# A change to a kernel

A Trainium2 kernel in Tile for eight cores. Each change is traced through the code before it is run; then its result is given, and at the end why.

## The inputs

From the reference program:

~~~python
kernel_name = 'mk_audio_tower_d1_tok_audfeat768_r4_3706cc'
~~~

The reference program's inputs, by name, type and shape, before any split over the cores:

~~~text
x: bfloat16 [4, 750, 192]
L0_tok_W_in: bfloat16 [384, 192]
L0_tok_conv_w: bfloat16 [384, 1, 4]
L0_tok_conv_b: bfloat16 [384]
L0_tok_W_x: bfloat16 [384, 384]
L0_tok_W_z: bfloat16 [384, 384]
L0_tok_W_out: bfloat16 [192, 384]
L0_tok_gamma: bfloat16 [192]
L0_tok_beta: bfloat16 [192]
L0_attn_w_attn: bfloat16 [576, 192]
L0_attn_b_attn: bfloat16 [576]
L0_attn_w_proj: bfloat16 [192, 192]
L0_attn_b_proj: bfloat16 [192]
L0_ffn_Wqk: bfloat16 [192, 384]
L0_ffn_bqk: bfloat16 [384]
L0_ffn_Wv: bfloat16 [3, 192, 64]
L0_ffn_bv: bfloat16 [3, 64]
L0_ffn_conv_w: bfloat16 [64, 1, 3]
L0_ffn_conv_b: bfloat16 [64]
L0_ffn_glob: bfloat16 [4, 64]
L0_ffn_pos_bias: bfloat16 [64, 64]
L0_ffn_Wg1: bfloat16 [192, 32]
L0_ffn_bg1: bfloat16 [32]
L0_ffn_Wg2: bfloat16 [32, 3]
L0_ffn_bg2: bfloat16 [3]
L0_ffn_Wp: bfloat16 [192, 192]
L0_ffn_bp: bfloat16 [192]
~~~

## The kernel

This version passes the check below.

~~~python
import functools
import numpy as np
import ml_dtypes
import concourse.bass as bass
from concourse import mybir
from concourse.libnrt import (
    TRN2_NUM_CORES_PER_NODE as NODE,
    PhysicalAddress,
    get_dma_mask_from_physical,
    logical_to_physical_core_id,
)
from concourse.kernels.custom_comms.operand import DstId, remote_transfer
dt = mybir.dt
F32, BF16, F16 = dt.float32, dt.bfloat16, dt.float16
AF = mybir.ActivationFunctionType
OP = mybir.AluOpType
AX = mybir.AxisListType
ET = mybir.EngineType
P = "L0_tok_"
A = "L0_attn_"
M = "L0_ffn_"
GROUPS = [list(range(8))]
NS = 6
NT = 3
T_OUT = 749
NCOL = [64 + 128 * (2 * T + 1) for T in range(NT)]
HPT = [4, 2, 2]
C_ID0, C_ID5, C_DM, C_VM, C_VAL, C_HM, C_W = 0, 68, 136, 200, 328, 332, 338
ORDER = """
iw gx gz iw gx gz gx iw gz gx gz gx x0 gx gz x0 iw gz ow iw x2 ow x0 x2 x1 x0 x2 x1 c0 x2 c2 c0 x1 c2 g0 x1 g2
g0 cw y0 c1 g2 y0 c1 y2 aw n0 n0 aw n0 n0 y2 g1 n2 n0 n2 n0 n2 n2 aw n0 g1 n2 n0 n2 n0 aw aw y1 n2 aw aw y1 n2
aw n0 n2 n1 n0 n1 n0 n1 n1 q0 n2 n0 n1 n2 q0 n1 q0 q0 q0 n1 n2 n1 n2 q2 n1 q0 q0 q2 n1 m02 q2 q2 n1 m02 m01 q0
n1 q2 m02 n1 m01 q1 m01 m02 q2 m00 q1 q1 q1 q1 m00 m20 q1 q1 m20 m00 m01 m10 q1 m00 m11 m20 m10 p0 q2 p0 m11
m10 m10 q2 p0 m20 m10 m11 p0 p0 m20 m10 p0 m20 p0 p0 m12 p0 m20 p0 m12 m11 m20 m12 m11 m12 p0 m11 m12 p0 m21
p0 r0 m21 m12 r0 r0 m22 p1 m21 m21 p0 m22 w0 p1 k0 m21 m22 m21 k0 p1 k0 m21 p1 m22 k0 p1 m22 m21 p1 p1 m22 p1
p1 m22 p1 m22 p1 p2 p1 p2 p1 ga p2 ga r1 p2 ga r1 r1 p2 p1 ga k1 p2 ga w0 ga p2 w0 ga w1 p2 ga k1 p2 k1 ga w0
e10 p2 ga e00 k1 e10 p2 p2 ga p2 e00 r2 e10 gb r2 r2 ga ga e00 gb ga e00 p2 gb k2 ga w2 ga w2 ga w1 o0 gb o0
gb w2 o0 gb gb k2 w1 w2 o0 gb w1 e20 gb o0 gb e11 o0 e20 gb e10 o0 k2 e11 e20 o0 e20 gb k2 gb e21 e20 e11 gb
gb e11 gb e21 o1 gb e20 o1 e21 o1 e21 e21 o1 o1 e21 o1 o2 o1 fl o2 o1 fl o2 fl o2 fl fl o2 fl o2 o2 o2
"""
def input_shard_spec():
    return {"x": (("core_a", "core_b"), None, None)}
def _tables():
    t = np.zeros((2, 128, C_W), np.float32)
    one = np.zeros((2, 1, NS * 64), np.float32)
    i = np.arange(128)
    for c in range(2):
        id0 = np.eye(67, k=1 - c)
        t[c, :67, C_ID0 : C_ID0 + 67] = id0
        id5 = np.eye(67, k=-20 * c)
        t[c, :67, C_ID5 : C_ID5 + 67] = id5
        t[c, :64, C_DM : C_DM + 64] = i[:64, None] <= i[None, :64]
        t[c, 64:, C_DM : C_DM + 64] = c
        tok = 128 * (4 + i // 64) + 64 * c + i % 64
        t[c, :, C_VM : C_VM + 128] = (tok < T_OUT)[None]
        t[c, :, C_VAL] = c
        t[c, :, C_VAL + 1] = 1 - c
        t[c, np.arange(96), C_HM + np.arange(96) // 16] = 1
        s, k = np.divmod(np.arange(NS * 64), 64)
        one[c, 0] = (128 * s + 64 * c + k) < T_OUT
    neg = np.zeros((2, 128, 2, 128), np.float32)
    for c in range(2):
        for u in range(2):
            rows = slice(64 * u, 64 * u + 64)
            neg[c, rows, u + 1 :] = -1e30
            neg[c, rows, u, :64] = np.where(i[None, :64] <= i[:64, None], 0, -1e30)
            neg[c, rows, u, 64:] = 0 if c else -1e30
    sel = np.zeros((128, 12, 128), np.float32)
    sel[np.arange(12), np.arange(12)] = 1
    bf = ml_dtypes.bfloat16
    return t.astype(bf), one.astype(np.float16), neg.astype(bf), sel.astype(bf)
@functools.cache
def _phys(lg, node):
    return PhysicalAddress.from_phys(logical_to_physical_core_id(lg, node, trn_type="TRN2"))
def send_pair(cc, tc, sem, dst, src):
    for arm in tc.SwitchCoreId([ET.Pool], n=4 * NODE):
        peer = _phys(arm.logical ^ 1, arm.node_id_4 & 1)
        mask = get_dma_mask_from_physical(arm.pa.phys, peer.phys)
        cc.remote_dma_fused(
            [
                remote_transfer(
                    dst_ids=[DstId(rid=peer.rid, pnc=peer.pnc)],
                    dma_engine_mask=mask,
                    remote_sem=sem.sem,
                    src=src,
                    dst=dst,
                )
            ]
        )
        cc.wait_inc(sem, mask.bit_count(), acquire=[dst], expected_ns=1500)
def kernel(tc, ins, outs):
    nc = tc.nc
    out = outs[0]
    pe, act, dve, pool, sp = nc.tensor, nc.scalar, nc.vector, nc.gpsimd, nc.sync
    t_np, one_np, neg_np, sel_np = _tables()
    negtab = nc.inline_tensor(neg_np.reshape(2, 128, 256), name="neg_mask")
    seltab = nc.inline_tensor(sel_np.reshape(128, 12 * 128), name="selectors")
    tab = nc.inline_tensor(t_np, name="core_tables")
    onetab = nc.inline_tensor(one_np, name="valid_rows")
    idtab = nc.inline_tensor(np.eye(128).astype(ml_dtypes.bfloat16), name="identity")
    pid = nc.partition_id()
    par = pid % 2
    with (
        tc.sbuf_pool(name="w", bufs=1) as wp,
        tc.sbuf_pool(name="acts", bufs=1) as ap,
        tc.sbuf_pool(name="rot", bufs=4) as rp,
        tc.psum_pool(name="gen", bufs=3) as gp,
        tc.psum_pool(name="scr", bufs=2) as scp,
        tc.psum_pool(name="acc", bufs=1) as avp,
    ):
        def bank(shape, d=F32):
            return gp.tile(shape, d, name="bk", tag="bk")
        def big():
            return scp.tile([128, 2, 512], F32, name="sc", tag="sc")
        every = ap.tile([128, NT, 8, 192], BF16, name="every")
        zero = wp.tile([128, 512], BF16, name="zero")
        dve.memset(zero[:], 0.0)
        idt = wp.tile([128, 128], BF16, name="idt")
        act.dma_start(out=idt[:], in_=idtab[:, :])
        win = wp.tile([128, 3, 192], BF16, name="win")
        act.dma_start(out=win[:], in_=ins[P + "W_in"][:, :].rearrange("(p a) d -> p a d", a=3))
        cw = wp.tile([128, 3, 4], BF16, name="cw")
        pool.dma_start(out=cw[:], in_=ins[P + "conv_w"][:, :, :].rearrange("(p a) o k -> p a (o k)", a=3))
        x = ins["x"]
        xw = wp.tile([67, NS, 192], BF16, name="xw")
        sp.dma_start(out=xw[:, 0, :], in_=x[0, bass.ds(par * 63, 67), :])
        sp.dma_start(
            out=xw[:, 1:5, :], in_=x[0, bass.ds(par * 64 + 127, 512), :].rearrange("(s r) d -> r s d", r=128)[0:67]
        )
        sp.dma_start(out=xw[:, 5, :], in_=x[0, bass.ds(par * 44 + 639, 67), :])
        ct = wp.tile([128, C_W], BF16, name="ct")
        sp.dma_start(out=ct[:], in_=tab[bass.ds(par, 1), :, :].rearrange("a p w -> p (a w)"))
        wxz = wp.tile([128, 2, 3, 384], BF16, name="wxz")
        act.dma_start(out=wxz[:, 0], in_=ins[P + "W_x"][:, :].rearrange("(p a) d -> p a d", a=3))
        act.dma_start(out=wxz[:, 1], in_=ins[P + "W_z"][:, :].rearrange("(p a) d -> p a d", a=3))
        act.preload_act_table_set("silu_and_others")
        cb = wp.tile([128, 3], BF16, name="cb")
        pool.dma_start(out=cb[:], in_=ins[P + "conv_b"][:].rearrange("(p a) -> p a", a=3))
        wor = wp.tile([96, 2, 384], BF16, name="wor")
        pool.dma_start(out=wor[:], in_=ins[P + "W_out"][:, :].rearrange("(a p) d -> p a d", p=96))
        gam = wp.tile([128, 192], BF16, name="gam")
        pool.dma_start(out=gam[:], in_=ins[P + "gamma"][:].unsqueeze(0).to_broadcast([128, 192]))
        bet = wp.tile([128, 192], BF16, name="bet")
        pool.dma_start(out=bet[:], in_=ins[P + "beta"][:].unsqueeze(0).to_broadcast([128, 192]))
        war = wp.tile([96, 6, 192], BF16, name="war")
        sp.dma_start(out=war[:], in_=ins[A + "w_attn"][:, :].rearrange("(a p) d -> p a d", p=96))
        wqkv = wp.tile([128, 2, 3, 192], BF16, name="wqkv")
        dve.memset(wqkv[96:128], 0.0)
        sp.dma_start(
            out=wqkv[96:97, 1].rearrange("p a d -> p (a d)"), in_=ins[A + "b_attn"][:].unsqueeze(0)
        )
        wpr = wp.tile([96, 2, 192], BF16, name="wpr")
        sp.dma_start(out=wpr[:], in_=ins[A + "w_proj"][:, :].rearrange("(a p) d -> p a d", p=96))
        wpT = wp.tile([128, 2, 192], BF16, name="wpT")
        dve.memset(wpT[96:128], 0.0)
        sp.dma_start(out=wpT[96:97, 1, :], in_=ins[A + "b_proj"][:].unsqueeze(0))
        hk = ap.tile([128, NT, 2, 2, 2, 64], F16, name="hk")
        h2k = ap.tile([128, NT, 2, 2, 2, 64], F16, name="h2k")
        edge = ap.tile([128, 2, 2 * NS + 4], F16, name="edge")
        dve.memset(h2k[96:128], 0.0)
        dve.memset(hk[96:128], 0.0)
        pool.memset(hk[96:97], 1.0)
        pool.memset(edge[:], 0.0)
        sp.dma_start(
            out=h2k[96:97, :, 0, 1, :, :].rearrange("p t s k -> p t (s k)"),
            in_=onetab[bass.ds(par, 1), :, :].rearrange("a p (t k) -> (a p) t k", k=128),
        )
        def ldc(name, w, bias, width):
            t = wp.tile([128, 2, width], BF16, name=name)
            dve.memset(t[96:128], 0.0)
            sp.dma_start(out=t[0:96], in_=w[:, :].rearrange("(a p) d -> p a d", p=96))
            sp.dma_start(out=t[96:97, 1, :], in_=bias)
            return t
        wqk = ldc("wqk", ins[M + "Wqk"], ins[M + "bqk"][:].unsqueeze(0), 384)
        wv2 = wp.tile([128, 2, 192], BF16, name="wv2")
        dve.memset(wv2[96:128], 0.0)
        wvr = ins[M + "Wv"]
        for a in range(2):
            sp.dma_start(
                out=wv2[0:96, a].rearrange("p (e d) -> p e d", d=64),
                in_=wvr[:, 96 * a : 96 * a + 96, :].rearrange("e c d -> c e d"),
            )
        sp.dma_start(
            out=wv2[96:97, 1, :].rearrange("p (e d) -> p e d", d=64), in_=ins[M + "bv"][:, :].unsqueeze(0)
        )
        wg1 = ldc("wg1", ins[M + "Wg1"], ins[M + "bg1"][:].unsqueeze(0), 32)
        wg2 = wp.tile([33, 3], BF16, name="wg2")
        sp.dma_start(out=wg2[0:32, :], in_=ins[M + "Wg2"][:, :])
        sp.dma_start(out=wg2[32:33, :], in_=ins[M + "bg2"][:].unsqueeze(0))
        wpp = ldc("wpp", ins[M + "Wp"], ins[M + "bp"][:].unsqueeze(0), 192)
        cwb = wp.tile([97, 64, 3], BF16, name="cwb")
        sp.dma_start(
            out=cwb[:].rearrange("p a b -> p (a b)"),
            in_=ins[M + "conv_w"][:, :, :].rearrange("a b c -> (a b c)").unsqueeze(0).to_broadcast([97, 192]),
        )
        cb0 = wp.tile([64, 1], BF16, name="cb0")
        sp.dma_start(out=cb0[:], in_=ins[M + "conv_b"][:].unsqueeze(1))
        cbf = wp.tile([128, 3], F32, name="cbf")
        pool.tensor_copy(cbf[:], cb[:])
        neg = wp.tile([128, 2], F32, name="neg")
        dve.memset(neg[:, 0:1], -0.5)
        dve.memset(neg[:, 1:2], 0.5)
        diag = wp.tile([128, 3, 4, 128], BF16, name="diag")
        for a in range(3):
            dve.tensor_tensor(
                diag[:, a],
                idt[:].unsqueeze(1).to_broadcast([128, 4, 128]),
                cw[:, a, :].unsqueeze(2).to_broadcast([128, 4, 128]),
                op=OP.mult,
            )
        id16 = wp.tile([128, 128], F16, name="id16")
        pool.tensor_copy(id16[:], idt[:])
        valf = wp.tile([128, 2], F32, name="valf")
        pool.tensor_copy(valf[:], ct[:, C_VAL : C_VAL + 2])
        cb0f = wp.tile([64, 1], F32, name="cb0f")
        pool.tensor_copy(cb0f[:], cb0[:])
        dmk = ct[:, C_DM : C_DM + 64]
        NPR = 3
        prob = [[ap.tile([128, HPT[T], 64 + NCOL[T]], BF16, name=f"pr{T}_{i}") for i in range(NPR)] for T in range(NT)]
        for T in range(NT):
            for i in range(NPR):
                pool.memset(prob[T][i][:, :, 0:64], 0.0)
        pr_n = [0] * NT
        vA = ap.tile([128, NS, 12, 17], BF16, name="vA")
        pool.memset(vA[:, :, :, 16:17], 1.0)
        v2 = ap.tile([128, NS, 3, 65], BF16, name="v2")
        pool.memset(v2[:, :, :, 64:65], 1.0)
        yT = [ap.tile([128, 2, 128], F16, name=f"yT{T}") for T in range(NT)]
        cT = [ap.tile([128, 2, 128], F16, name=f"cT{T}") for T in range(NT)]
        for t in yT + cT:
            pool.memset(t[96:128], 0.0)
            pool.memset(t[96:97, 1, :], 1.0)
        g1 = ap.tile([33, NT, 128], F16, name="g1")
        pool.memset(g1[32:33], 1.0)
        qz = ap.tile([128, NT, 2, 6, 128], BF16, name="qz")
        kT = ap.tile([128, 2, NS, 128], BF16, name="kT")
        dve.memset(kT[96:128], 0.0)
        qs = ap.tile([128, NT, 2, 128], BF16, name="qs")
        dve.memset(qs[96:128], 0.0)
        ND = 4
        prd = [ap.tile([128, 4, 256], BF16, name=f"prd{i}") for i in range(ND)]
        for t in prd:
            pool.memset(t[:, :, 0:64], 0.0)
        prd_n = [0]
        q2 = ap.tile([128, 3, NT, 128], BF16, name="q2")
        k2 = ap.tile([128, 2, NS, 128], BF16, name="k2")
        for t in (q2[64:128, 0], q2[0:64, 1], q2[64:128, 2], k2[64:128, 1]):
            pool.memset(t, 0.0)
        h = ap.tile([128, NT, 192], F32, name="h")
        h2 = ap.tile([128, NT, 192], F32, name="h2")
        we = ap.tile([128, NT, 3], F32, name="we")
        o = ap.tile([128, NT, 192], BF16, name="o")
        av = avp.tile([128, 2, 256], F32, name="av")
        rall = ap.tile([128, 15 * NT], F32, name="rall")
        pool.memset(every[:].rearrange("p t r d -> p (t r d)").bitcast(F32), 0.0)
        def warm(n):
            b = bank([128, 512])
            for _ in range(n):
                pe.matmul(b[:], zero[:, 0:128], zero[:], start=True, stop=True)
        winT = wp.tile([96, 2, 3, 128], BF16, name="winT")
        def in_weights():
            warm(11)
            yield
            for k in range(2):
                b = bank([96, 3, 128], BF16)
                for a in range(3):
                    pe.transpose(b[:, a, :], win[:, a, 96 * k : 96 * k + 96], idt[:])
                yield
                (dve.tensor_copy if k else act.copy)(winT[:, k], b[:])
                yield
        wT = wp.tile([128, 2, 3, 3, 128], BF16, name="wT")
        woT = wp.tile([128, 3, 192], BF16, name="woT")
        def gate_weights(w):
            for e in range(3):
                b = bank([128, 3, 128], BF16)
                for a in range(3):
                    pe.transpose(b[:, a, :], wxz[:, w, a, e:384:3], idt[:])
                yield
                (act.copy if (e + w) % 2 else dve.tensor_copy)(wT[:, w, e], b[:])
                yield
        def out_weights():
            b = bank([128, 3, 192], BF16)
            for a in range(3):
                for d in range(2):
                    pe.transpose(b[:, a, 96 * d : 96 * d + 96], wor[:, d, a:384:3], idt[0:96, 0:96])
            yield
            dve.tensor_copy(woT[:], b[:])
            yield
        def attn_weights():
            for q in range(3):
                b = bank([96, 2, 192], BF16)
                for c in range(2):
                    for d in range(2):
                        pe.transpose(
                            b[:, c, 96 * d : 96 * d + 96], war[:, 2 * q + d, 96 * c : 96 * c + 96], idt[0:96, 0:96]
                        )
                yield
                act.copy(wqkv[0:96, :, q], b[:])
                yield
            b = bank([96, 2, 192], BF16)
            for c in range(2):
                for d in range(2):
                    pe.transpose(b[:, c, 96 * d : 96 * d + 96], wpr[:, d, 96 * c : 96 * c + 96], idt[0:96, 0:96])
            yield
            act.copy(wpT[0:96], b[:])
            yield
        cq = wp.tile([128, 2, 3, 64], BF16, name="cq")
        dve.memset(cq[96:128], 0.0)
        cwv = cwb[:].rearrange("p d k -> p k d")
        y_bank = {}
        xe_s, hT_s, sg_s = {}, {}, {}
        def stage1a(T):
            b = bank([96, 2, 2, 68], BF16)
            for u in range(2):
                s = 2 * T + u
                ident = {0: ct[0:67, C_ID0 : C_ID0 + 67], 5: ct[0:67, C_ID5 : C_ID5 + 67]}.get(s, idt[0:67, 0:67])
                for c in range(2):
                    pe.transpose(b[:, c, u, 0:67], xw[:, s, 96 * c : 96 * c + 96], ident)
            yield
            xT = rp.tile([96, 2, 2, 67], BF16, name="xT")
            dve.tensor_copy(xT[:], b[:, :, :, 0:67])
            yield
            b = bank([128, 3, 134])
            for a in range(3):
                for c in range(2):
                    pe.matmul(
                        b[:, a, :], winT[:, c, a, :], xT[:, c].rearrange("p u r -> p (u r)"), start=(c == 0), stop=(c == 1)
                    )
            yield
            xe = rp.tile([128, 3, 2, 67], F16, name="xe")
            act.copy(xe[:].rearrange("p a u r -> p a (u r)"), b[:])
            xe_s[T] = xe
            yield
        def conv(T):
            xe = xe_s[T]
            b = bank([128, 3, 2, 64])
            for a in range(3):
                for k in range(4):
                    pe.matmul(b[:, a], diag[:, a, k, :], xe[:, a, :, k : k + 64], start=(k == 0), stop=(k == 3))
            yield
            hT = rp.tile([128, 3, 128], F16, name="hT")
            for a in range(3):
                act.activation(hT[:, a, :], b[:, a].rearrange("p u r -> p (u r)"), AF.Silu, bias=cbf[:, a : a + 1])
            hT_s[T] = hT
            yield
        def gates(T):
            hT = hT_s[T]
            sc = big()
            for w in range(2):
                for a in range(3):
                    for e in range(3):
                        pe.matmul(
                            sc[:, w, 128 * a : 128 * a + 128], wT[:, w, e, a, :], hT[:, e, :], start=(e == 0), stop=(e == 2)
                        )
            yield
            sg = rp.tile([128, 2, 384], F16, name="sg")
            act.activation(sg[:], sc[:, :, 0:384], AF.Silu)
            sg_s[T] = sg
            yield
        def mixer_out(T):
            sg = sg_s[T]
            g = rp.tile([128, 384], F16, name="g")
            dve.tensor_tensor(g[:], sg[:, 0], sg[:, 1], op=OP.mult)
            yield
            y = bank([128, 192])
            for a in range(3):
                pe.matmul(y[:], g[:, 128 * a : 128 * a + 128], woT[:, a, :], start=(a == 0), stop=(a == 2))
            y_bank[T] = y
            yield
        def stats(src):
            st = rp.tile([128, 6], F32, name="st")
            mv = rp.tile([128, 2], F32, name="mv")
            dve.bn_stats(st[:], src)
            yield
            dve.bn_aggr(mv[:], st[:])
            yield
            return mv
        def pow_(o_, a_, e):
            pool.tensor_tensor(o_, a_, neg[:, 0:1] if e < 0 else neg[:, 1:2], op=OP.pow)
        def layer_norm(src, T, dst, valid):
            mv = yield from stats(src)
            rs = rp.tile([128, 1], F32, name="rs")
            pool.tensor_scalar(rs[:], mv[:, 1:2], 1e-5, None, op0=OP.add)
            pow_(rs[:], rs[:], -0.5)
            yield
            hn = rp.tile([128, 192], F16, name="hn")
            dve.tensor_scalar(hn[:], src, mv[:, 0:1], rs[:], op0=OP.subtract, op1=OP.mult)
            yield
            b = bank([96, 2, 2, 64], F16)
            for c in range(2):
                pe.transpose(b[:, c].rearrange("p u r -> p (u r)"), hn[:, 96 * c : 96 * c + 96], id16[:])
            yield
            if valid:
                vm = ct[0:96, C_VM : C_VM + 128].rearrange("p (u r) -> p u r", r=64)
                dve.tensor_tensor(dst, b[:], vm.unsqueeze(1).to_broadcast([96, 2, 2, 64]), op=OP.mult)
            else:
                dve.tensor_copy(dst, b[:])
            yield
        def tok_norm(T):
            y = y_bank[T]
            mv = yield from stats(y[:])
            sd = rp.tile([128, 1], F32, name="sd")
            pow_(sd[:], mv[:, 1:2], 0.5)
            pool.tensor_scalar(sd[:], sd[:], float(np.sqrt(192.0 / 191.0)), 1e-6, op0=OP.mult, op1=OP.add)
            yield
            yn = rp.tile([128, 192], F32, name="yn")
            dve.scalar_tensor_tensor(yn[:], y[:], mv[:, 0:1], gam[:], op0=OP.subtract, op1=OP.mult)
            yield
            ri = rp.tile([128, 1], F32, name="ri")
            dve.reciprocal(ri[:], sd[:])
            yield
            dve.scalar_tensor_tensor(h[:, T, :], yn[:], ri[:], bet[:], op0=OP.mult, op1=OP.add)
            yield
            yield from layer_norm(h[:, T, :], T, hk[0:96, T, 0], False)
        def exchange1(cc, T):
            fl = lambda half: hk[0:96, T, half].rearrange("p c u r -> p (c u r)")
            send_pair(cc, tc, cc.sems[T], fl(1), fl(0))
            yield
        def exchange2(cc, T, sem):
            fl = lambda half: h2k[0:97, T, half].rearrange("p c u r -> p (c u r)")
            send_pair(cc, tc, cc.sems[sem + T], fl(1), fl(0))
            yield
            e4 = edge[:, :, 2 + 4 * T : 6 + 4 * T].rearrange("p c (u e) -> p c u e", e=2)
            pool.tensor_copy(e4, h2k[:, T, 1, :, :, 0:64:63])
            yield
        def lin(o_, w, src, cs):
            pe.matmul(o_, w[:, 0, cs], src[:, 0], start=True, stop=False)
            pe.matmul(o_, w[:, 1, cs], src[:, 1], start=False, stop=True)
        def qkv(T):
            s = slice(2 * T, 2 * T + 2)
            own, both = hk[:, T, 0], hk[:, T].rearrange("p h c u r -> p c u h r")
            b = bank([96, 2, 2, 64])
            for g_ in range(2):
                lin(b[:, g_], wqkv[:, :, 0], own, slice(96 * g_, 96 * g_ + 96))
            yield
            act.copy(qs[0:96, T], b[:].rearrange("p t u r -> p t (u r)"))
            yield
            hm = ct[:, C_HM : C_HM + 6].unsqueeze(2).to_broadcast([128, 6, 128])
            for g_, eng in enumerate((dve, pool)):
                eng.tensor_tensor(qz[:, T, g_], qs[:, T, g_].unsqueeze(1).to_broadcast([128, 6, 128]), hm, op=OP.mult)
                yield
            b = bank([96, 2, 256])
            for g_ in range(2):
                lin(
                    b[:, g_].rearrange("p (s h r) -> p s h r", s=2, h=2),
                    wqkv[:, :, 1],
                    both,
                    slice(96 * g_, 96 * g_ + 96),
                )
            yield
            (act.copy if T == 0 else dve.tensor_copy)(kT[0:96, :, s, :], b[:].rearrange("p t (s k) -> p t s k", s=2))
            yield
            b = bank([128, 2, 192])
            for u in range(2):
                for half in range(2):
                    rows, ks = slice(64 * half, 64 * half + 64), hk[:, T, half, :, u]
                    pe.matmul(b[rows, u], ks[:, 0], wqkv[:, 0, 2], start=True, stop=False)
                    pe.matmul(b[rows, u], ks[:, 1], wqkv[:, 1, 2], start=False, stop=True)
            yield
            dve.tensor_copy(vA[:, s, :, 0:16], b[:].rearrange("p s (h d) -> p s h d", d=16))
            yield
        def places(T):
            return [(2 * T + 1, 0), (2 * T, 64)] + [(j, 192 + 128 * j) for j in range(2 * T)]
        def attend(T, ops, scale, dst, v, mask_eng, stride=512):
            n = len(ops)
            pl = places(T)
            pr = prob[T][pr_n[T] % NPR]
            pr_n[T] += 1
            for part in [pl] if T < 2 else [pl[:3], pl[3:]]:
                c_lo, c_hi = part[0][1], part[-1][1] + 128
                sc = big()
                flat = sc[:].rearrange("p a b -> p (a b)")
                for j, c0 in part:
                    for i, (kf, q) in enumerate(ops):
                        base = stride * i + c0 - c_lo
                        if j == 2 * T + 1:
                            pe.matmul(flat[:, base : base + 64], kf(j), q[:, 64:128], start=True, stop=True)
                        else:
                            pe.matmul(flat[:, base : base + 128], kf(j), q, start=True, stop=True)
                w = c_hi - c_lo
                yield
                src = flat.rearrange("p (h w) -> p h w", w=stride)[:, 0:n, 0:w]
                act.activation(pr[:, 0:n, 64 + c_lo : 64 + c_hi], src, AF.Exp, scale=scale)
                yield
                if c_lo == 0:
                    seg = pr[:, 0:n, 64:192].rearrange("p h (u r) -> p h u r", r=64)
                    mask_eng.tensor_tensor(
                        seg, seg, dmk.unsqueeze(1).unsqueeze(1).to_broadcast([128, n, 2, 64]), op=OP.mult
                    )
                    yield
            for i in range(n):
                order = pl[2:] + [pl[1], pl[0]]
                for m, (j, c0) in enumerate(order):
                    c = 0 if j == 2 * T + 1 else 64 + c0
                    pe.matmul(dst(i), pr[:, i, c : c + 128], v(i, j), start=(m == 0), stop=(m == len(order) - 1))
            yield
        def heads4(T, u):
            pd = prd[prd_n[0] % ND]
            prd_n[0] += 1
            sc = big()
            view = sc[:].rearrange("p a (h w) -> p a h w", w=256)
            for a in range(2):
                g_, r_ = divmod(4 * u + 2 * a, 6)
                qq = qz[:, T, g_, r_ : r_ + 2]
                pe.matmul(view[:, a, :, 0:64], kT[:, g_, 2 * T + 1], qq[:, :, 64:128], start=True, stop=True)
                pe.matmul(view[:, a, :, 64:192], kT[:, g_, 2 * T], qq, start=True, stop=True)
            yield
            act.activation(
                pd[:, :, 64:256], sc[:].rearrange("p a (h w) -> p (a h) w", w=256)[:, :, 0:192], AF.Exp, scale=0.25
            )
            yield
            seg = pd[:, :, 64:192].rearrange("p h (u r) -> p h u r", r=64)
            dve.tensor_tensor(seg, seg, dmk.unsqueeze(1).unsqueeze(1).to_broadcast([128, 4, 2, 64]), op=OP.mult)
            yield
            po = rp.tile([128, T, 2, 512], BF16, name="po", tag=f"po{T}") if T else None
            runs = [(0, 4)] if u != 1 else [(0, 2), (2, 2)]
            for t in range(T):
                sc = big()
                for a in range(2):
                    for i, n in runs:
                        g_, r_ = divmod(4 * u + i, 6)
                        qq = qz[:, T, g_, r_ : r_ + n].rearrange("p h k -> p (h k)")
                        pe.matmul(
                            sc[:, a, 128 * i : 128 * (i + n)], kT[:, g_, 2 * t + a], qq, start=True, stop=True
                        )
                yield
                act.activation(po[:, t], sc[:], AF.Exp, scale=0.25)
                yield
            for i in range(4):
                hd = 4 * u + i
                dst = av[:, T % 2, 17 * hd : 17 * hd + 17]
                for j in range(2 * T):
                    pe.matmul(dst, po[:, j // 2, j % 2, 128 * i : 128 * i + 128], vA[:, j, hd, :], start=(j == 0), stop=False)
                pe.matmul(dst, pd[:, i, 128:256], vA[:, 2 * T, hd, :], start=(T == 0), stop=False)
                pe.matmul(dst, pd[:, i, 0:128], vA[:, 2 * T + 1, hd, :], start=False, stop=True)
            yield
        def mha(T):
            return [heads4(T, u) for u in range(3)]
        def to_T(src, dst):
            b = bank([96, 2, 128], F16)
            for c in range(2):
                pe.transpose(b[:, c], src[:, 96 * c : 96 * c + 96], id16[:])
            yield
            dve.tensor_copy(dst, b[:])
            yield
        def proj(T, slot):
            a4 = av[:, slot, 0:204].rearrange("p (h d) -> p h d", d=17)
            rec = rall[:, 12 * T : 12 * T + 12]
            ys = rp.tile([128, 12, 16], F16, name="ys")
            dve.reciprocal(rec, a4[:, :, 16])
            yield
            dve.tensor_tensor(ys[:], a4[:, :, 0:16], rec.unsqueeze(2).to_broadcast([128, 12, 16]), op=OP.mult)
            yield
            yield from to_T(ys[:].rearrange("p h d -> p (h d)"), yT[T][0:96])
            b = bank([128, 192])
            pe.matmul(b[:], yT[T][:, 0], wpT[:, 0], start=True, stop=False)
            pe.matmul(b[:], yT[T][:, 1], wpT[:, 1], start=False, stop=True)
            yield
            dve.tensor_tensor(h2[:, T, :], b[:], h[:, T, :], op=OP.add)
            yield
            yield from layer_norm(h2[:, T, :], T, h2k[0:96, T, 0], T == 2)
        hw_s = {}
        def own2(T):
            return h2k[:, T, 0]
        def q12(T):
            b = bank([128, 2, 2, 64])
            lin(b[64:128, 0], wqk, own2(T), slice(64, 128))
            lin(b[0:64, 1], wqk, own2(T), slice(128, 192))
            yield
            dve.tensor_copy(q2[64:128, 1, T], b[64:128, 0].rearrange("p u r -> p (u r)"))
            dve.tensor_copy(q2[0:64, 2, T], b[0:64, 1].rearrange("p u r -> p (u r)"))
            yield
            hw = rp.tile([128, 2, 2, 66], F16, name="hw")
            pool.tensor_copy(hw[:, :, :, 1:65], own2(T))
            hw_s[T] = hw
            yield
        def kv2(T):
            s = slice(2 * T, 2 * T + 2)
            both = h2k[:, T].rearrange("p h c u r -> p c u h r")
            b = bank([128, 2, 2, 2, 64])
            lin(b[:, 0], wqk, both, slice(192, 320))
            lin(b[0:64, 1], wqk, both, slice(320, 384))
            yield
            dve.tensor_copy(k2[:, 0, s, :], b[:, 0].rearrange("p s h r -> p s (h r)"))
            dve.tensor_copy(k2[0:64, 1, s, :], b[0:64, 1].rearrange("p s h r -> p s (h r)"))
            yield
            b = bank([128, 2, 192])
            for u in range(2):
                for half in range(2):
                    rows, ks = slice(64 * half, 64 * half + 64), h2k[:, T, half, :, u]
                    pe.matmul(b[rows, u], ks[:, 0], wv2[:, 0], start=True, stop=False)
                    pe.matmul(b[rows, u], ks[:, 1], wv2[:, 1], start=False, stop=True)
            yield
            dve.tensor_copy(v2[:, s, :, 0:64], b[:].rearrange("p s (h d) -> p s h d", d=64))
            yield
        def q0(T):
            def halo(first):
                k = 2 * (2 * T + 1 + first) + 1
                return edge[:, :, k : k + 4].rearrange("p c (u e) -> p c u e", e=2)
            tmp = rp.tile([128, 2, 2, 2], F32, name="tmp")
            dve.tensor_scalar(tmp[:], halo(-1), valf[:, 1:2], None, op0=OP.mult)
            yield
            hw = hw_s[T]
            dve.scalar_tensor_tensor(hw[:, :, :, 0:66:65], halo(0), valf[:, 0:1], tmp[:], op0=OP.mult, op1=OP.add)
            yield
            b = bank([64, 2, 64])
            for k in range(3):
                pe.matmul(b[:], cq[:, 0, k, :], hw[:, 0, :, k : k + 64], start=(k == 0), stop=False)
                pe.matmul(b[:], cq[:, 1, k, :], hw[:, 1, :, k : k + 64], start=False, stop=(k == 2))
            yield
            dve.tensor_scalar(q2[0:64, 0, T], b[:].rearrange("p u r -> p (u r)"), cb0f[:], None, op0=OP.add)
            yield
        def gate(Ts):
            n = len(Ts)
            b = bank([128, 512])
            for i, T in enumerate(Ts):
                gb = b[0:32, 128 * i : 128 * i + 128].rearrange("p (u r) -> p u r", r=64)
                lin(gb, wg1, own2(T), slice(0, 32))
            yield
            dve.tensor_scalar(
                g1[0:32, Ts[0] : Ts[0] + n, :].rearrange("p t k -> p (t k)"), b[0:32, 0 : 128 * n], 0.0, None, op0=OP.max
            )
            yield
            b = bank([128, n, 4])
            for i, T in enumerate(Ts):
                pe.matmul(b[:, i, 0:3], g1[:, T, :], wg2[:], start=True, stop=True)
            lg = rp.tile([128, n, 3], F32, name="lg", tag=f"lg{n}")
            z = rp.tile([128, n, 3], F32, name="z", tag=f"z{n}")
            kp = rp.tile([128, n, 3], F32, name="kp", tag=f"kp{n}")
            m1 = rp.tile([128, n, 1], F32, name="m1", tag=f"m1{n}")
            m2 = rp.tile([128, n, 1], F32, name="m2", tag=f"m2{n}")
            m3 = rp.tile([128, n, 1], F32, name="m3", tag=f"m3{n}")
            tt = dve.tensor_tensor
            def bc(t):
                return t[:, :, 0].unsqueeze(2).to_broadcast([128, n, 3])
            yield
            dve.tensor_reduce(m1[:], b[:, :, 0:3], axis=AX.X, op=OP.max)
            yield
            tt(z[:], b[:, :, 0:3], bc(m1), op=OP.subtract)
            yield
            act.activation(z[:], z[:], AF.Exp)
            yield
            dve.tensor_reduce(m1[:], z[:], axis=AX.X, op=OP.add)
            yield
            dve.reciprocal(m1[:], m1[:])
            yield
            tt(z[:], z[:], bc(m1), op=OP.mult)
            yield
            tt(m2[:], z[:, :, 1:2], z[:, :, 2:3], op=OP.min)
            tt(m3[:], z[:, :, 0:1], z[:, :, 1:2], op=OP.min)
            dve.tensor_reduce(m1[:], z[:], axis=AX.X, op=OP.max)
            yield
            tt(kp[:, :, 0:1], z[:, :, 0:1], m2[:], op=OP.is_ge)
            tt(kp[:, :, 2:3], z[:, :, 2:3], m3[:], op=OP.is_gt)
            tt(z[:], z[:], bc(m1), op=OP.subtract)
            yield
            act.activation(z[:], z[:], AF.Exp)
            yield
            pool.tensor_tensor(m2[:], kp[:, :, 0:1], kp[:, :, 2:3], op=OP.add)
            pool.tensor_scalar(kp[:, :, 1:2], m2[:], -1.0, 2.0, op0=OP.mult, op1=OP.add)
            yield
            pool.tensor_tensor(z[:], z[:], kp[:], op=OP.mult)
            yield
            dve.tensor_reduce(m1[:], z[:], axis=AX.X, op=OP.add)
            yield
            dve.reciprocal(m1[:], m1[:])
            yield
            pool.tensor_tensor(we[:, Ts[0] : Ts[0] + n, :], z[:], bc(m1), op=OP.mult)
            yield
        def experts(T, slot, groups):
            def e_ops(e):
                return (lambda j: k2[:, e // 2, j], q2[:, e, T])
            units = []
            for ce in groups:
                unit = attend(
                    T,
                    [e_ops(e) for e in ce],
                    0.125,
                    lambda i, ce=ce: av[:, slot, 65 * ce[i] : 65 * ce[i] + 65],
                    lambda i, j, ce=ce: v2[:, j, ce[i], :],
                    dve,
                    512 if T else 256,
                )
                units.append(unit)
            return units
        def combine(T, slot):
            a4 = av[:, slot, 0:195].rearrange("p (h d) -> p h d", d=65)
            rec = rp.tile([128, 3], F32, name="rec2")
            cmb = rp.tile([128, 3, 64], F16, name="cmb")
            inv = rall[:, 36 + 3 * T : 39 + 3 * T]
            dve.reciprocal(inv, a4[:, :, 64])
            yield
            dve.tensor_tensor(rec[:], inv, we[:, T, :], op=OP.mult)
            yield
            dve.tensor_tensor(cmb[:], a4[:, :, 0:64], rec[:].unsqueeze(2).to_broadcast([128, 3, 64]), op=OP.mult)
            yield
            yield from to_T(cmb[:].rearrange("p h d -> p (h d)"), cT[T][0:96])
            b = bank([128, 192])
            pe.matmul(b[:], cT[T][:, 0], wpp[:, 0], start=True, stop=False)
            pe.matmul(b[:], cT[T][:, 1], wpp[:, 1], start=False, stop=True)
            yield
            dve.tensor_tensor(o[:, T, :], b[:], h2[:, T, :], op=OP.add)
            yield
        flag = ap.tile([1, 8], F32, name="flag")
        flags = ap.tile([1, 8, 8], F32, name="flags")
        bad = ap.tile([1, 1], dt.int32, name="bad")
        one1 = wp.tile([128, 1], F32, name="one1")
        pool.memset(one1[:], 1.0)
        def check(cc, sem):
            good = ap.tile([128, 15 * NT], F32, name="good")
            low = ap.tile([128, 1], F32, name="low")
            dve.tensor_scalar(good[:], rall[:], 1e25, None, op0=OP.is_le)
            yield
            dve.scalar_tensor_tensor(good[:], rall[:], 1e-30, good[:], op0=OP.is_ge, op1=OP.mult)
            yield
            dve.tensor_reduce(low[:], good[:], axis=AX.X, op=OP.min)
            yield
            b = bank([1, 8])
            pe.matmul(b[:, 0:1], low[:], one1[:], start=True, stop=True)
            yield
            dve.tensor_copy(flag[:], b[:, 0:1].to_broadcast([1, 8]))
            yield
            inc = cc.remote_dma_broadcast_einops(
                flags[:].rearrange("p r f -> p r f"), flag[:], remote_sem=sem, repeat="R p f -> S p R f"
            )
            cc.wait_inc(sem, inc, acquire=[flags[:]])
            yield
        def verdict():
            tot = ap.tile([1, 1], F32, name="tot")
            dve.tensor_reduce(tot[:], flags[:, :, 0], axis=AX.X, op=OP.add)
            dve.tensor_scalar(bad[:], tot[:], 1023.5, None, op0=OP.is_lt)
        def attend_shifted(T, ops, scale, dst, v, negm, sel):
            n = len(ops)
            nk = 2 * T + 2
            m = rp.tile([128, 12], F32, name="mx")
            nm = rp.tile([128, 2, 128], BF16, name="nm")
            dve.memset(nm[:], 0.0)
            for i, (kf, q) in enumerate(ops):
                flat = big()[:].rearrange("p a b -> p (a b)")
                for j in range(nk):
                    pe.matmul(flat[:, 128 * j : 128 * j + 128], q, kf(j), start=True, stop=True)
                tail = flat[:, 256 * T : 256 * T + 256]
                dve.tensor_tensor(tail, tail, negm[:], op=OP.add)
                dve.tensor_reduce(m[:, i : i + 1], flat[:, 0 : 128 * nk], axis=AX.X, op=OP.max)
            dve.tensor_scalar(nm[:, 0, 0:n], m[:, 0:n], -1.0, None, op0=OP.mult)
            dve.tensor_tensor(m[:, 0:n], m[:, 0:n], nm[:, 0, 0:n], op=OP.add)
            dve.tensor_scalar(nm[:, 1, 0:n], m[:, 0:n], -1.0, None, op0=OP.mult)
            b = bank([128, 2, 128], BF16)
            for w in range(2):
                pe.transpose(b[:, w], nm[:, w], idt[:])
            mt = rp.tile([128, 2, 128], BF16, name="mt")
            dve.tensor_copy(mt[:], b[:])
            pl = places(T)
            for i, (kf, q) in enumerate(ops):
                pr = prob[T][0]
                for part in [pl] if T < 2 else [pl[:3], pl[3:]]:
                    c_lo, c_hi = part[0][1], part[-1][1] + 128
                    flat = big()[:].rearrange("p a b -> p (a b)")
                    for j, c0 in part:
                        qs = slice(64, 128) if j == 2 * T + 1 else slice(0, 128)
                        o_ = flat[:, c0 - c_lo : c0 - c_lo + qs.stop - qs.start]
                        pe.matmul(o_, sel[:, i, :], mt[:, 0, qs], start=True, stop=False)
                        pe.matmul(o_, sel[:, i, :], mt[:, 1, qs], start=False, stop=False)
                        pe.matmul(o_, kf(j), q[:, qs], start=False, stop=True)
                    s_ = flat[:, 0 : c_hi - c_lo]
                    dve.tensor_scalar(s_, s_, 1.0, None, op0=OP.min)
                    act.activation(pr[:, 0, 64 + c_lo : 64 + c_hi], s_, AF.Exp, scale=scale)
                    if c_lo == 0:
                        seg = pr[:, 0, 64:192].rearrange("p (u r) -> p u r", r=64)
                        dve.tensor_tensor(seg, seg, dmk.unsqueeze(1).to_broadcast([128, 2, 64]), op=OP.mult)
                order = pl[2:] + [pl[1], pl[0]]
                for k_, (j, c0) in enumerate(order):
                    c = 0 if j == 2 * T + 1 else 64 + c0
                    pe.matmul(dst(i), pr[:, 0, c : c + 128], v(i, j), start=(k_ == 0), stop=(k_ == len(order) - 1))
        def shifted_pass():
            negm = wp.tile([128, 256], BF16, name="negm")
            sp.dma_start(out=negm[:], in_=negtab[bass.ds(par, 1), :, :].rearrange("a p w -> p (a w)"))
            sel = wp.tile([128, 12, 128], BF16, name="sel")
            sp.dma_start(out=sel[:].rearrange("p h w -> p (h w)"), in_=seltab[:, :])
            heads = []
            for hd in range(12):
                g_, r_ = divmod(hd, 6)
                heads.append((lambda j, g_=g_: kT[:, g_, j], r_, g_))
            with tc.collective(replica_groups=GROUPS, shared_outs=[h2k[:], every[:]], sems=2 * NT) as c2:
                for T in range(NT):
                    attend_shifted(
                        T,
                        [(kf, qz[:, T, g_, r_]) for kf, r_, g_ in heads],
                        0.25,
                        lambda i: av[:, 0, 17 * i : 17 * i + 17],
                        lambda i, j: vA[:, j, i, :],
                        negm,
                        sel,
                    )
                    finish(proj(T, 0))
                    finish(exchange2(c2, T, 0))
                for T in range(NT):
                    finish(q12(T))
                    finish(kv2(T))
                for T in range(NT):
                    finish(q0(T))
                    finish(gate([T]))
                    attend_shifted(
                        T,
                        [(lambda j, e=e: k2[:, e // 2, j], q2[:, e, T]) for e in range(3)],
                        0.125,
                        lambda i: av[:, 1, 65 * i : 65 * i + 65],
                        lambda i, j: v2[:, j, i, :],
                        negm,
                        sel,
                    )
                    finish(combine(T, 1))
                    send_out(c2, c2.sems[NT + T], T)
            for T in range(NT):
                store(T)
        def finish(gen):
            for _ in gen:
                pass
        def conv_weights():
            for c in range(2):
                r_ = 96 + c
                pool.tensor_tensor(
                    cq[0:r_, c], wqk[0:r_, c, 0:64].unsqueeze(1).to_broadcast([r_, 3, 64]), cwv[0:r_], op=OP.mult
                )
            yield
        def send_out(cc, sem, T):
            for arm in tc.SwitchCoreId([ET.Pool], n=4 * NODE):
                rank = arm.logical % 8
                node = arm.node_id_4 & 1
                home = arm.logical - rank
                root = _phys(home, node)
                mask = get_dma_mask_from_physical(arm.pa.phys, root.phys)
                cc.remote_dma_fused(
                    [
                        remote_transfer(
                            dst_ids=[DstId(rid=root.rid, pnc=root.pnc)],
                            dma_engine_mask=mask,
                            remote_sem=sem.sem,
                            src=o[:, T, :],
                            dst=every[:, T, rank, :],
                        )
                    ]
                )
                if rank == 0:
                    n = sum(
                        get_dma_mask_from_physical(_phys(home + r, node).phys, root.phys).bit_count() for r in range(8)
                    )
                    cc.wait_inc(sem, n, acquire=[every[:, T]], expected_ns=2500)
        def store(T):
            for u in range(2):
                base = 128 * (2 * T + u)
                for c in range(2):
                    n = min(64, T_OUT - base - 64 * c)
                    dst = bass.AP(
                        tensor=out[:, :, :].tensor,
                        offset=(base + 64 * c) * 192,
                        ap=[[192, n], [T_OUT * 192, 4], [1, 192]],
                    )
                    (sp, act if T == 2 else sp)[c].dma_start(out=dst, in_=every[64 * u : 64 * u + n, T, c:8:2, :])
        def chain(*gens):
            for g_ in gens:
                yield from g_
        with (
            tc.manual_schedule(engines={ET.PE, ET.Activation, ET.DVE, ET.Pool}),
            tc.collective(replica_groups=GROUPS, shared_outs=[hk[:], h2k[:], every[:], flags[:]], sems=10) as cc,
        ):
            def send(T):
                send_out(cc, cc.sems[6 + T], T)
                yield
            units = {"iw": in_weights(), "gx": gate_weights(0), "gz": gate_weights(1), "ow": out_weights()}
            units |= {"aw": attn_weights(), "cw": conv_weights()}
            for T in range(NT):
                units |= {f"x{T}": stage1a(T), f"c{T}": conv(T), f"g{T}": gates(T), f"y{T}": mixer_out(T)}
                units |= {f"n{T}": chain(tok_norm(T), exchange1(cc, T)), f"q{T}": qkv(T)}
                units |= {f"m{T}{i}": u for i, u in enumerate(mha(T))}
                units |= {f"p{T}": chain(proj(T, T % 2), exchange2(cc, T, 3)), f"r{T}": q12(T), f"k{T}": kv2(T), f"w{T}": q0(T)}
                ex = [[[0, 2, 1]], [[1, 2], [0]], [[0, 1], [2]]][T]
                units |= {f"e{T}{i}": u for i, u in enumerate(experts(T, 1 - T // 2, ex))}
                units[f"o{T}"] = chain(combine(T, 1 - T // 2), send(T))
            units |= {"ga": gate([0, 1]), "gb": gate([2]), "fl": check(cc, cc.sems[9])}
            for name in ORDER.split():
                next(units[name])
            for name, unit in units.items():
                assert next(unit, "end") == "end", name
            for T in (0, 1, 2):
                store(T)
        verdict()
        redo = nc.values_load(bad[0:1, 0:1], min_val=0, max_val=1)
        with tc.If(redo == 1):
            shifted_pass()
~~~

## The check

Each version is built for the chip and then run in the instruction-level simulator with its race detector on. The run must end, and the outputs must be finite and agree with the reference within bounds. A version can fail by a data race, a semaphore race, a deadlock, NaN or inf, wrong values, a read of memory that it has not written, or a refusal by the build. The simulator fills memory that was never written with NaN and refuses most reads of bytes that still belong to an earlier tile. Tile gives a tile its slot at its first write; tiles of one tag take their slots in the order in which the code first writes them, while other ready work may be reordered; a deadlock over slots is found when the kernel is built.

## Change 1, to the kernel above

~~~diff
--- before.py
+++ after.py
@@ -380,8 +380,7 @@
         def layer_norm(src, T, dst, valid):
             mv = yield from stats(src)
             rs = rp.tile([128, 1], F32, name="rs")
-            pool.tensor_scalar(rs[:], mv[:, 1:2], 1e-5, None, op0=OP.add)
-            pow_(rs[:], rs[:], -0.5)
+            pool.tensor_scalar(rs[:], mv[:, 1:2], 1e-5, -0.5, op0=OP.add, op1=OP.pow)
             yield
             hn = rp.tile([128, 192], F16, name="hn")
             dve.tensor_scalar(hn[:], src, mv[:, 0:1], rs[:], op0=OP.subtract, op1=OP.mult)
~~~

### Trace

1. The diff has one hunk, in `layer_norm`. Two Pool instructions, `pool.tensor_scalar(rs[:], mv[:, 1:2], 1e-5, None, op0=OP.add)` and `pow_(rs[:], rs[:], -0.5)`, become one `pool.tensor_scalar` with a second stage `op1=OP.pow` and second scalar -0.5. Buffers touched: `rs` (fp32 [128, 1], pool `rot`, bufs=4), `mv` (fp32 [128, 2]), and `neg[:, 0:1]`, which is no longer read here. No PSUM bank, semaphore name or shape changes.

2. Arithmetic. The old pair gives t = var + 1e-5, then t ** neg[:, 0:1], where `dve.memset(neg[:, 0:1], -0.5)`. The new line applies op0 with the first scalar and op1 with the second: (var + 1e-5) ** (-0.5). Is the operand order reversed at either stage? The neighbouring `pool.tensor_scalar(sd[:], sd[:], float(np.sqrt(192.0 / 191.0)), 1e-6, op0=OP.mult, op1=OP.add)` has the same slot order with no reverse flag, and the old tensor_tensor took base first and exponent second. For var = 1 the result is about 0.999995 both ways. For var = 0 it is 1e-5 ** -0.5, about 316, finite. The intermediate was stored as fp32 before, so dropping that store costs no more than a rounding.

3. Could the base be negative and yield NaN? `mv[:, 1:2]` is the variance from `dve.bn_aggr(mv[:], st[:])`, the same value the old line read, and 1e-5 is still added before the power. The base is the same as before.

4. Who writes what is read? `stats` writes `mv` on DVE before it returns; the generator then runs the Pool line. Pool reads `mv` across engines, and Tile draws that dependency from the access, as it did for the old first instruction. The removed `pow_` read and wrote `rs` in place on Pool, so the edge inside that pair goes away. The later reader is `dve.tensor_scalar(hn[:], src, mv[:, 0:1], rs[:], ...)`; its wait now rests on the single writer of `rs`.

5. Slots of tag `rs`. There are six calls: `layer_norm` for T = 0, 1, 2 through `tok_norm`, then T = 0, 1, 2 through `proj`. Before and after, the first write of each `rs` is the Pool `tensor_scalar`, so first-write order is the same. With four slots, the fifth call takes the first slot after the first `hn` read. One writer less per tile adds no holder.

6. Does the unit order break? The hunk keeps its one `yield` after the Pool work, so `layer_norm` has the same number of yields. The counts of `n0`, `n1`, `n2`, `p0`, `p1`, `p2` in `ORDER` need no adjustment, and `assert next(unit, "end") == "end"` still sees exhausted generators. `shifted_pass` drives `proj` through `finish`, which is insensitive to the number of instructions.

7. Is `neg` left in a bad state? `neg[:, 0:1]` keeps its memset and loses its readers; `neg[:, 1:2]` is still read by `pow_(sd[:], mv[:, 1:2], 0.5)` in `tok_norm`. The first branch of `pow_` is unused, which is plain Python.

8. Engine and memory. Input and output are SBUF fp32 [128, 1], so the rule that GpSimd cannot touch PSUM is met. Neighbouring Pool work on `rs` is gone, so no chained Pool read across cores remains; each partition reads its own `mv`.

9. Is pow legal as the second ALU stage of a Pool tensor_scalar with an immediate? The kernel shows `OP.pow` on Pool only in tensor_tensor, with exponents held in a tile, and shows two-stage immediates on Pool only for mult and add. Each ingredient is present, but the combination is not. The Trainium skill does not say which ALU operations that form accepts. The constant tile `neg`, made only to feed exponents, is a mild sign that the immediate form was avoided; nothing printed establishes a refusal. This stays the open risk.

10. Weighing. Ordering, slots, yields and numerics close in steps 2 to 8. The riskiest new access is the Pool write of `rs` by the fused instruction, closed on ordering by the dependent `hn` line. The only fault in view is a possible build refusal of pow in this form, unsupported by any printed line. The forecast is a pass, with refusal by the build as the main alternative.

Verdict before the run: it passes the check (chance of passing: 64 in 100).

### Result

The version was refused by the build.

~~~text
AssertionError: tensor_scalar on nc.gpsimd: op0=add and op1=pow must each be one of bypass, add, subtract, mult, max, min, is_equal, is_gt, is_ge, is_le, is_lt, the Pool engine's TENSOR_SCALAR op set (neuron-cc: NCC_IXCG966 "Instruction engine check failed (Pool)"; a bit-vector op pair is a Vector-engine-only form there, NCC_IBIR766). not_equal and the bit-vector ops run on nc.vector.tensor_scalar; divide, pow, mod and abs_max on neither engine's tensor_scalar
~~~

## Why change 1 failed

Another version passed the same check. Against the failing version (the hunks that bear on the fault; 6 others are left out):

~~~diff
--- before.py
+++ after.py
@@ -377,10 +379,11 @@
             return mv
         def pow_(o_, a_, e):
             pool.tensor_tensor(o_, a_, neg[:, 0:1] if e < 0 else neg[:, 1:2], op=OP.pow)
-        def layer_norm(src, T, dst, valid):
+        def layer_norm(src, T, dst, valid, early=False):
             mv = yield from stats(src)
             rs = rp.tile([128, 1], F32, name="rs")
-            pool.tensor_scalar(rs[:], mv[:, 1:2], 1e-5, -0.5, op0=OP.add, op1=OP.pow)
+            pool.tensor_scalar(rs[:], mv[:, 1:2], 1e-5, None, op0=OP.add)
+            pow_(rs[:], rs[:], -0.5)
             yield
             hn = rp.tile([128, 192], F16, name="hn")
             dve.tensor_scalar(hn[:], src, mv[:, 0:1], rs[:], op0=OP.subtract, op1=OP.mult)
~~~

The rule comes from the message: on `nc.gpsimd` each op of a `tensor_scalar` must be one of bypass, add, subtract, mult, max, min, is_equal, is_gt, is_ge, is_le, is_lt. The changed line is `pool.tensor_scalar(rs[:], mv[:, 1:2], 1e-5, -0.5, op0=OP.add, op1=OP.pow)`. Its op0 is in the set and its op1 is not, so the assertion fires while the kernel is being built; shapes, values and order play no part. The message adds that pow belongs to neither engine's `tensor_scalar`, so naming `dve` in the same line would not be accepted either.

The passing code kept pow out of that form: `pow_` issues `pool.tensor_tensor(..., op=OP.pow)` with the exponent read from the tile `neg`, and `tensor_scalar` only did the add.

The repair restores those two lines, `pool.tensor_scalar(rs[:], mv[:, 1:2], 1e-5, None, op0=OP.add)` and `pow_(rs[:], rs[:], -0.5)`, in the hunk that contains `layer_norm`'s header. That removes the cause itself, since the unsupported form is gone; the only other edit in that hunk, the `early` parameter, does not bear on it.

On a chip. The build refuses this version, so no program exists and nothing reaches a chip.

The trace in hindsight. Step 9 went wrong. It asked the deciding question, whether pow is legal as the second stage of a Pool `tensor_scalar`, and noted that `neg` was "made only to feed exponents", but called that "a mild sign" and let step 10 forecast a pass. The printed code showed more: in `tok_norm`, `pow_(sd[:], mv[:, 1:2], 0.5)` stands right before a Pool `tensor_scalar` with two immediate stages, and both exponents are memset into a tile. A fixed exponent carried by a tile where a scalar slot would serve is strong evidence against the immediate form, though the printed code does not state the op set itself.

Step 2 took the neighbour's mult and add as a model for operand order, which says nothing about which ops are allowed. Step 8 settled legality by memory and dtype and left the ops to step 9. Its remark on chained Pool reads is beside the point: in the old pair each partition of `rs` is written and read by the same core. Steps 3, 4, 6 and 7 hold. Step 5 undercounts: six calls of `rs` come from the units in `ORDER`, and `finish(proj(T, 0))` in `shifted_pass` adds three more, nine in all. Each of the nine is first written by the same Pool `tensor_scalar` before and after the change, so its conclusion on slots stands.

To carry over. When a change folds an ALU op into another instruction form, check that op against the set that the form accepts on that engine; on Pool `tensor_scalar` pow is refused. A passing kernel that feeds a constant exponent through a tile is a warning that the immediate form may not exist.
